# A change to a kernel

A Trainium2 kernel in Tile. Each change is traced through the code before it is run; then its result is given, and at the end why.

## The inputs

From the reference program:

~~~python
kernel_name = 'mk_adj_resnorm_d2_adj_256_610800'
def setup_inputs(seed: int = 0):
    np.random.seed(seed)
    _w = jnp.asarray
    def _rec_inputs():
        import jax
        import jax.numpy as jnp
        _gk = jax.random.key(seed)
        x = -0.0005207 + 1.001 * jax.random.normal(jax.random.fold_in(_gk, 1), (8, 2048, 256), jnp.float32)
        _a = jax.random.bernoulli(jax.random.fold_in(_gk, 2), 0.0078125, (2048, 2048))
        _a = jnp.logical_or(_a, jnp.swapaxes(_a, -1, -2))
        _a = jnp.logical_or(_a, jnp.eye(2048, dtype=bool))
        adj = _a.astype(jnp.int32)
        return x, adj
    x, adj = _rec_inputs()
    def _L0_gnn_setup():
        import jax, jax.numpy as jnp
        import numpy as np
        import math
        CHUNK = 256
        NUM_HEADS = 4
        EPS = 1e-05
        key = jax.random.key(seed)
        ks = jax.random.split(key, 12)
        B, N, F = (4, 2048, 256)
        x = jax.random.normal(ks[0], (B, N, F), dtype=jnp.float32)
        adj_matrix = jax.random.randint(ks[1], (N, N), 0, 2, dtype=jnp.int32)
        s = 1.0 / math.sqrt(F)
        Wq = jax.random.normal(ks[2], (F, F), dtype=jnp.float32) * s
        bq = jnp.zeros((F,), dtype=jnp.float32)
        Wk = jax.random.normal(ks[3], (F, F), dtype=jnp.float32) * s
        bk = jnp.zeros((F,), dtype=jnp.float32)
        Wv = jax.random.normal(ks[4], (F, F), dtype=jnp.float32) * s
        bv = jnp.zeros((F,), dtype=jnp.float32)
        Wo = jax.random.normal(ks[5], (F, F), dtype=jnp.float32) * s
        bo = jnp.zeros((F,), dtype=jnp.float32)
        gamma = jnp.ones((F,), dtype=jnp.float32)
        beta = jnp.zeros((F,), dtype=jnp.float32)
        return {'x': x, 'adj_matrix': adj_matrix, 'Wq': Wq, 'bq': bq, 'Wk': Wk, 'bk': bk, 'Wv': Wv, 'bv': bv, 'Wo': Wo, 'bo': bo, 'gamma': gamma, 'beta': beta}
    _L0_gnn_all = _L0_gnn_setup()
    _L0_gnn_in = {k: v for k, v in _L0_gnn_all.items() if k in ('Wq', 'bq', 'Wk', 'bk', 'Wv', 'bv', 'Wo', 'bo', 'gamma', 'beta', )}
    del _L0_gnn_all
    def _L1_gnn_setup():
        import jax, jax.numpy as jnp
        import numpy as np
        B, N, IN_F = (8, 1024, 256)
        N_H, D_F = (4, 64)
        NEG_SLOPE = 0.2
        key = jax.random.key(seed)
        k1, k2, k3, k4 = jax.random.split(key, 4)
        h = jax.random.normal(k1, (B, N, IN_F), dtype=jnp.float32)
        adj = jax.random.randint(k2, (N, N), 0, 2, dtype=jnp.int32)
        W = jax.random.normal(k3, (IN_F, N_H * D_F), dtype=jnp.float32) * IN_F ** (-0.5)
        a = jax.random.normal(k4, (N_H, 2 * D_F), dtype=jnp.float32) * D_F ** (-0.5)
        return {'h': h, 'adj': adj, 'W': W, 'a': a}
    _L1_gnn_all = _L1_gnn_setup()
    _L1_gnn_in = {k: v for k, v in _L1_gnn_all.items() if k in ('W', 'a', )}
    del _L1_gnn_all
    return {
        "x": x,
        "adj": adj,
        "L0_gnn_Wq": _L0_gnn_in["Wq"],
        "L0_gnn_bq": _L0_gnn_in["bq"],
        "L0_gnn_Wk": _L0_gnn_in["Wk"],
        "L0_gnn_bk": _L0_gnn_in["bk"],
        "L0_gnn_Wv": _L0_gnn_in["Wv"],
        "L0_gnn_bv": _L0_gnn_in["bv"],
        "L0_gnn_Wo": _L0_gnn_in["Wo"],
        "L0_gnn_bo": _L0_gnn_in["bo"],
        "L0_gnn_gamma": _L0_gnn_in["gamma"],
        "L0_gnn_beta": _L0_gnn_in["beta"],
        "L1_gnn_W": _L1_gnn_in["W"],
        "L1_gnn_a": _L1_gnn_in["a"],
    }
~~~

## The kernel

This version passes the check below. Parts that the changes do not touch are left out, as marked.

~~~python
from contextlib import ExitStack
import concourse.bass as bass
import concourse.tile as tile
from concourse import mybir
from concourse.masks import make_identity
from concourse._compat import with_exitstack
F32 = mybir.dt.float32
BF16 = mybir.dt.bfloat16
F8 = mybir.dt.float8e4
I32 = mybir.dt.int32
I8 = mybir.dt.int8
AF = mybir.ActivationFunctionType
ALU = mybir.AluOpType
AX = mybir.AxisListType
P = 128
CH = 512
@with_exitstack
def adj_resnorm_kernel(
    ctx: ExitStack,
    tc: tile.TileContext,
    x: bass.AP,
    adj: bass.AP,
# ... lines 23 to 36 left out
):
    nc = tc.nc
    B, N, F = x.shape
    H, D = a_src.shape
    NT = N // P
    NCH = N // CH
    KC = F // P
    HP = H // 2
    D1 = D + 1
    EPS = 1e-5
    SLOPE = 0.2
    CHUNK = 256
    NK = N // CHUNK
    KT = CHUNK // P
    QT = CH // P
    CLIP = 10.0 * 8.0
    FAR = 100.0
    BANKS = (8, 8)
    PIECES = (6, 5, 5)
    assert D == 64 and KC == HP and 2 * D == P and sum(BANKS) == NT
    ROOT_F = 16.0
    assert ROOT_F * ROOT_F == F
    SQ = 32
    QS = HP * NK
    HALVES = (slice(0, D), slice(D, P))
    WHOLE = (slice(0, P),)
    SLOTS = NCH * QS
    PAIRS = SLOTS // 2
    QP = QS // 2
    UNITS = [(m, h) for m in range(len(BANKS)) for h in range(H)]
    FIRST = [sum(BANKS[:m]) for m in range(len(BANKS))]
    TILES = len(UNITS) * NT
    STEP = TILES // SLOTS
    LATE = 8
    WIDE = max(BANKS)
    AHEAD_E = 5
    AHEAD_P = 8
    ROOMS_P = 5
    LAST = 4
    n_banks = WIDE // QT
    assert TILES == STEP * SLOTS and NT % 2 == 0 and all(n == WIDE for n in BANKS)
    consts = ctx.enter_context(tc.tile_pool(name="consts", bufs=1))
    big = ctx.enter_context(tc.tile_pool(name="big", bufs=1))
    prp = ctx.enter_context(tc.tile_pool(name="prp", bufs=6))
    ep = ctx.enter_context(tc.tile_pool(name="ep", bufs=3))
    slabs = ctx.enter_context(tc.tile_pool(name="slabs", bufs=2))
    edges = ctx.enter_context(tc.tile_pool(name="edges", bufs=6))
    blocks = ctx.enter_context(tc.tile_pool(name="blocks", bufs=2))
    small = ctx.enter_context(tc.tile_pool(name="small", bufs=2))
    psA = ctx.enter_context(tc.tile_pool(name="psA", bufs=1, space=bass.MemoryType.PSUM))
    psL = ctx.enter_context(tc.tile_pool(name="psL", bufs=1, space=bass.MemoryType.PSUM))
# ... lines 88 to 99 left out
    def two_banks(shape, name):
        turn_of[0] = (turn_of[0] + 1) % 3
        return psA.tile(shape, F32, tag=f"psA{turn_of[0]}", name=name)
    def one_bank(shape, name, kind=F32):
        bank_of[0] ^= 1
        return psL.tile(shape, kind, tag=f"psL{bank_of[0]}", name=name)
    qT = big.tile([P, KC, N], F32, tag="qT", name="qT")
    kT = big.tile([P, KC, N], F32, tag="kT", name="kT")
    h1 = big.tile([P, NT, F], F32, tag="h1", name="h1")
    vaug = big.tile([P, NT, H, D1], F32, tag="vaug", name="vaug")
# ... lines 110 to 114 left out
    identb = consts.tile([P, P], BF16, tag="identb", name="identb")
    make_identity(nc, identb)
    identf = consts.tile([P, P], F32, tag="identf", name="identf")
    make_identity(nc, identf)
    def weights(ap, name):
        t = consts.tile([P, KC, F], F32, tag=name, name=name)
        nc.scalar.dma_start(out=t, in_=ap.rearrange("(c p) f -> p c f", p=P))
        return t
    def column(ap, name):
        t = consts.tile([P, KC], F32, tag=name, name=name)
        nc.scalar.dma_start(out=t, in_=ap.rearrange("(c p) -> p c", p=P))
        return t
    def row(ap, name):
        t = consts.tile([P, F], F32, tag=name, name=name)
        nc.scalar.dma_start(out=t, in_=ap.partition_broadcast(P))
        return t
# ... lines 131 to 140 left out
    w1_sb = consts.tile([P, KC, F + 2 * H], F32, tag="w1_sb", name="w1_sb")
    nc.scalar.dma_start(out=w1_sb[:, :, :F], in_=w1.rearrange("(c p) f -> p c f", p=P))
    nhalf = consts.tile([P, QT], F32, tag="nhalf", name="nhalf")
# ... lines 144 to 146 left out
    for a in (a_src, a_dst):
        a_sb = small.tile([P, F], F32, tag="acc", name="a_sb")
        nc.scalar.dma_start(out=a_sb, in_=a.rearrange("h d -> (h d)").partition_broadcast(P))
        aa.append(a_sb)
    def finish_constants():
        for k, a_sb in enumerate(aa):
            for c in range(KC):
                wa = small.tile([P, F], F32, tag="ee", name="wa")
# ... lines 155 to 175 left out
    def send():
        while outgoing:
            outgoing.pop(0)()
    pieces, slow = [], [False]
    def drip(n=1):
        while pieces and n:
            pieces.pop(0)[1]()
            n -= 1
    def post(key, transfer, dst, src):
        for k in range(QT):
            pieces.append((key, lambda k=k: transfer(out=dst(k), in_=src(k))))
        if not slow[0]:
            drip(len(pieces))
    def need(key):
        at = [k for k, piece in enumerate(pieces) if piece[0] == key]
        if at:
            drip(at[-1] + 1)
    class Masks:
        def __init__(self):
            self.pieces = [
                (QT * q + u, m) for q in range(NCH) for m in range(len(PIECES)) for u in range(QT)
            ]
            self.raw, self.bits, self.done = [], [], []
            self.next = 0
        def step(self):
            send()
            if self.next < len(self.pieces):
                t, m = self.pieces[self.next]
                n, j0 = PIECES[m], sum(PIECES[:m])
                araw = ep.tile([P, max(PIECES) * P], I32, tag="e", name="araw")
                nc.sync.dma_start(
                    out=araw[:, : n * P], in_=adj[t * P : (t + 1) * P, j0 * P : (j0 + n) * P]
                )
                self.raw.append((t, m, araw))
                self.next += 1
            if self.bits:
                t, m, ab = self.bits.pop(0)
                self.turn(t, m, ab)
            if len(self.raw) > 2 or (self.raw and self.next == len(self.pieces)):
                t, m, araw = self.raw.pop(0)
                w = PIECES[m] * P
                ab = small.tile([P, max(PIECES) * P], BF16, tag="srow", name="ab")
                nc.vector.tensor_scalar(ab[:, :w], araw[:, :w], 0, None, ALU.not_equal)
                self.bits.append((t, m, ab))
        def left(self):
            return self.next < len(self.pieces) or self.raw or self.bits
        def turn(self, t, m, ab):
# ... lines 223 to 226 left out
            clip = small.tile([P, max(PIECES), P], I8, tag="ee", name="clip")
            nc.vector.tensor_scalar(clip[:, :n], pm[:, :n], 2 * CLIP, -CLIP, ALU.mult, ALU.add)
            edge = edges.tile([P, max(PIECES), P], F8, tag="et", name="edge")
# ... lines 230 to 233 left out
            def stores():
                nc.sync.dma_start(
                    out=clipD[q][:, j0 : j0 + n, u * P : (u + 1) * P], in_=clip[:, :n]
                )
                nc.sync.dma_start(out=edgeD[mi][:, j0 : j0 + n, at : at + P], in_=edge[:, :n])
            outgoing.append(stores)
    def by_node(dram, b, g):
        return dram[b, g * CH : (g + 1) * CH, :].rearrange("(t p) f -> p t f", p=P)
    def load_x(b, g, name):
        t = blocks.tile([P, QT, F], F32, tag="xb", name=name)
        at = by_node(x, b, g)
        post((name, b, g), nc.sync.dma_start, lambda k: t[:, k, :], lambda k: at[:, k, :])
        return t
    def load_squares(dst, src):
        for c in range(src.shape[1] // P):
            for a in range(P // SQ):
                f0 = c * P + a * SQ
                nc.sync.dma_start(
                    out=dst[a * SQ : (a + 1) * SQ, c, :].rearrange("r (k s) -> r k s", s=SQ),
                    in_=src[:, f0 : f0 + SQ].rearrange("(k r) s -> r k s", r=SQ),
                )
    def load_turned(dram, b, g, name, t=None):
        if t is None:
            t = blocks.tile([P, KC, CH], F32, tag="xb", name=name)
        load_squares(t, dram[b, g * CH : (g + 1) * CH, :])
        return t
    def turned_tile(name):
        if name == "xT":
            return prp.tile([P, KC, CH], F32, tag="pr", name=name)
        return blocks.tile([P, KC, CH], F32, tag="x1T", name=name, bufs=1)
    def turned(t, name):
        dst = turned_tile(name)
        nc.vector.transpose(dst.rearrange("p c n -> p (c n)"), t.rearrange("p c n -> p (c n)"))
        return dst
    def transposed(src, name, copy=nc.scalar.copy):
        dst = turned_tile(name)
        pt = two_banks([P, KC, CH], "pt")
        for c in range(KC):
            for k in range(QT):
                nc.tensor.transpose(
                    pt[:, c, k * P : (k + 1) * P], src[:, k, c * P : (c + 1) * P], identf
                )
        copy(dst, pt)
        return dst
    def project(b, g):
        cols = slice(g * CH, (g + 1) * CH)
        st = {}
        def load():
            if b == 0:
                st["x"] = load_x(b, g, "xp")
            else:
                t = prp.tile([P, KC, CH], F32, tag="pr", name="xp") if g % 2 else None
                st["x"] = load_turned(x, b, g, "xp", t)
        def turn():
            if b:
                st["xT"] = turned(st["x"], "xT")
            else:
                st["xT"] = transposed(st["x"], "xT", nc.vector.tensor_copy)
        def linear(dst, w, bias, apart=False, between=None):
            if apart:
                pps = [one_bank([P, CH], "pp") for _ in range(KC)]
# ... lines 295 to 327 left out
        return [
# ... lines 329 to 331 left out
            values,
            lambda between=None: linear(qT, wq_sb, bq_sb, b > 0 and g == NCH - 1, between),
        ]
    where = [(s // QS, s % QS // NK, s % NK) for s in range(SLOTS)]
    slab_of, probs, raws, accs = {}, {}, {}, {}
    spare = [1]
    def load_slab(p):
        q, hp, c = where[2 * p]
        slab = slabs.tile([P, 2 * KT, CH], I8, tag="slab", name="slab")
        nc.sync.dma_start(out=slab, in_=clipD[q][:, KT * c : KT * (c + 2), :])
        slab_of[p] = slab
    def unit(s, u):
# ... lines 344 to 358 left out
    def evict(s, u, ps):
        k = s % 2 * KT + u
        if spare and k >= KT:
            at = (s // 2 % 2 * KT + k - KT) * QT
            pr = h1[:, at : at + QT, :].rearrange("p (k t) f -> p k (t f)", k=2)
        else:
            pr = prp.tile([P, 2, CH], F32, tag="pr", name="pr")
        row = slab_of[s // 2][:, s % 2 * KT + u, :]
        nc.vector.scalar_tensor_tensor(
            pr,
            ps,
            -CLIP,
            row.unsqueeze(1).to_broadcast([P, 2, CH]),
            op0=ALU.max,
            op1=ALU.min,
        )
        probs.setdefault(s, []).append(pr)
    def units_of(p):
        return [(s, u) for s in (2 * p, 2 * p + 1) for u in range(KT)]
    def burst(p):
        us = units_of(p)
        pss = [unit(*us[k]) for k in range(3)]
        evict(*us[0], pss[0])
        pss.append(unit(*us[3]))
        return list(zip(us, pss))[1:]
    def exps(s, u):
        pr = probs[s][u]
        nc.scalar.activation(pr, pr, AF.Exp, scale=0.125)
    def product(s):
        q, hp, c = where[s]
        raws[s] = small.tile([P, 2, QT, D1], F32, tag="raw", name="raw")
# ... lines 390 to 405 left out
    def normalize(s, engine=nc.gpsimd):
        q, hp, c = where[s]
        raw = raws.pop(s)
        del probs[s]
        rd = small.tile([P, 2, QT, 1], F32, tag="rd", name="rd")
        nc.vector.reciprocal(rd, raw[:, :, :, D:D1])
        if c == 0:
            accs[q, hp] = small.tile([P, QT, 2, D], F32, tag="acc", name="acc")
        accv = accs[q, hp].rearrange("p t k d -> p k t d")
        part = accv
        if c:
            part = small.tile([P, 2, QT, D], F32, tag="part", name="part", bufs=1)
        engine.tensor_mul(part, raw[:, :, :, :D], rd.to_broadcast([P, 2, QT, D]))
        if c:
            engine.tensor_add(accv, accv, part)
    sums = {}
    def send_context(b, q, hp):
        acc = accs.pop((q, hp))
        cols = slice(hp * P, (hp + 1) * P)
        nc.scalar.dma_start(
            out=by_node(ctxD, b, q)[:, :, cols], in_=acc.rearrange("p t k d -> p t (k d)")
        )
    def load_context(b, q, hp):
        t = small.tile([P, 1, CH], F32, tag="ctx", name="ctx", bufs=1)
        load_squares(t, ctxD[b, q * CH : (q + 1) * CH, hp * P : (hp + 1) * P])
        sums[q, hp] = t
    def turn_context(q, hp):
        nc.vector.transpose(qT[:, hp, q * CH : (q + 1) * CH], sums.pop((q, hp))[:, 0, :])
    def context(q, hp):
        acc = accs.pop((q, hp))
        pt = two_banks([P, CH], "pt")
        for i in range(QT):
            nc.tensor.transpose(
                pt[:, i * P : (i + 1) * P], acc[:, i].rearrange("p k d -> p (k d)"), identf
            )
        nc.scalar.copy(qT[:, hp, q * CH : (q + 1) * CH], pt)
    class Norm:
        def __init__(self, src, name):
            self.src, self.name = src, name
            self.mv = small.tile([P, QT, 2], F32, tag="mv", name="mv_" + name, bufs=3)
        def stats(self, ks, beside=False):
            sts = []
            for k in ks:
                st = small.tile([P, 6], F32, tag="st", name="st_" + self.name, bufs=4)
                nc.vector.bn_stats(st, self.src[:, k, :])
                sts.append(st)
            for k, st in zip(ks, sts):
                nc.vector.bn_aggr(self.mv[:, k, :], st)
            if ks[-1] == QT - 1:
                self.rs = small.tile([P, QT], F32, tag="rs", name="rs_" + self.name, bufs=3)
                self.off = small.tile([P, QT], F32, tag="off", name="off_" + self.name, bufs=3)
                engine = nc.gpsimd if beside else nc.vector
                engine.tensor_scalar(self.rs, self.mv[:, :, 1], EPS, None, ALU.add)
                engine.tensor_scalar(self.off, self.mv[:, :, 0], -1.0, None, ALU.mult)
                nc.gpsimd.tensor_tensor(self.rs, self.rs, nhalf, ALU.pow)
                nc.gpsimd.tensor_mul(self.off, self.off, self.rs)
        def sums(self, ks):
            for k in ks:
                junk = small.tile([P, F], BF16, tag="junk", name="junk", bufs=1)
                nc.scalar.activation(
                    junk,
                    self.src[:, k, :],
                    AF.Copy,
                    scale=-1.0 / (F * ROOT_F),
                    accum_out=self.mv[:, k, 0:1],
                )
        def squares(self, ks):
            for k in ks:
                junk = small.tile([P, F], BF16, tag="junk", name="junk", bufs=1)
                nc.scalar.activation(
                    junk,
                    self.src[:, k, :],
                    AF.Square,
                    scale=1.0 / ROOT_F,
                    bias=self.mv[:, k, 0:1],
                    accum_out=self.mv[:, k, 1:2],
                )
        def factors(self):
            self.rs = small.tile([P, QT], F32, tag="rs", name="rs_" + self.name, bufs=3)
            self.off = small.tile([P, QT], F32, tag="off", name="off_" + self.name, bufs=3)
            nc.vector.tensor_scalar(self.rs, self.mv[:, :, 1], EPS, None, ALU.add)
            nc.vector.tensor_scalar(self.off, self.mv[:, :, 0], ROOT_F, None, ALU.mult)
            nc.gpsimd.tensor_tensor(self.rs, self.rs, nhalf, ALU.pow)
            nc.gpsimd.tensor_mul(self.off, self.off, self.rs)
        def apply(self, dst):
            for k in range(QT):
                nc.scalar.activation(
                    dst[:, k, :],
                    self.src[:, k, :],
                    AF.Identity,
                    bias=self.off[:, k : k + 1],
                    scale=self.rs[:, k : k + 1],
                )
    class Between:
        def __init__(self, b, g, sd, waug):
            self.b, self.g, self.sd, self.waug = b, g, sd, waug
            self.r = load_x(b, g, "xg")
            self.y = blocks.tile([P, QT, F], F32, tag="y", name="y")
        def bias(self):
            need(("xg", self.b, self.g))
            row = bo_sb.unsqueeze(1).to_broadcast([P, QT, F])
            nc.vector.tensor_add(self.r, self.r, row)
        def shift(self):
            row = beta_sb.unsqueeze(1).to_broadcast([P, QT, F])
            nc.vector.tensor_add(self.r, self.r, row)
        def output(self, us, parts=HALVES):
# ... lines 512 to 527 left out
            self.po = po
        def add(self, us):
            here = slice(us[0], us[0] + len(us))
            nc.vector.tensor_add(self.y[:, here, :], self.po, self.r[:, here, :])
            if us[0] == 0:
                self.a = Norm(self.y, "a")
        def scale(self):
            row = gamma_sb.unsqueeze(1).to_broadcast([P, QT, F])
            nc.vector.tensor_mul(self.y, self.y, row)
        def again(self):
            nc.vector.tensor_add(self.y, self.y, self.r)
            self.b2 = Norm(self.y, "b")
        def finish(self):
            self.b2.apply(self.y)
            nc.scalar.dma_start(out=by_node(x1D, self.b, self.g), in_=self.y)
        def load(self, t=None):
            self.t = load_turned(x1D, self.b, self.g, "x1t", t)
        def turn(self):
            self.x1T = turned(self.t, "x1T")
        def turn_all(self):
            self.x1T = transposed(self.y, "x1T")
        def values(self, us, parts=HALVES):
# ... lines 550 to 568 left out
    every = tuple(range(QT))
    FIRST_OF = {
# ... lines 571 to 574 left out
    MIDDLE_OF = {
# ... lines 576 to 580 left out
    FINALLY_OF = {
# ... lines 582 to 585 left out
    LAST_OF = {
# ... lines 587 to 589 left out
    NEXT_MIDDLE = {
# ... lines 591 to 595 left out
    NEXT_FINALLY = {
# ... lines 597 to 600 left out
    NEXT_LAST = {
# ... lines 602 to 604 left out
    def factors(b, sd, waug):
        s, d = sd[:, :H, :], sd[:, H:, :]
        top = small.tile([P, H], F32, tag="top", name="top")
        topb = top.unsqueeze(2).to_broadcast([P, H, NT])
        ed = small.tile([P, H, NT], F32, tag="ed", name="ed", bufs=1)
        gd = small.tile([P, H, NT], F32, tag="gd", name="gd")
        st = {}
        banks = one_bank if b + 1 < B else two_banks
        def most():
            nc.vector.tensor_reduce(top, d, AX.X, ALU.max)
            pt = banks([P, CH], "pt")
            nc.tensor.transpose(pt[:H, :P], top, identf)
            st["most"] = small.tile([H, 1], F32, tag="most", name="most")
            nc.vector.tensor_reduce(st["most"], pt[:H, :P], AX.X, ALU.max)
        def spread():
            pb = banks([P, CH], "pb")
            nc.tensor.matmul(
                pb[:, :H],
                lhsT=st["most"].to_broadcast([H, P]),
                rhs=identf[:H, :H],
                start=True,
                stop=True,
            )
            nc.vector.tensor_copy(top, pb[:, :H])
            nc.vector.tensor_add(s, s, topb)
            nc.vector.tensor_scalar(s, s, FAR, None, ALU.min)
            nc.scalar.activation(s, s, AF.Exp, scale=1.0 - SLOPE)
            nc.vector.tensor_sub(d, d, topb)
            nc.vector.tensor_scalar(d, d, -FAR, None, ALU.max)
            nc.scalar.activation(ed, d, AF.Exp)
            nc.scalar.activation(gd, d, AF.Exp, scale=SLOPE - 1.0)
        def rows():
            pr = banks([P, CH], "pr1")
            nc.tensor.transpose(pr[: H * NT, :P], s.rearrange("p h t -> p (h t)"), identf)
            flat = small.tile([H * NT, P], F32, tag="flat", name="flat", bufs=1)
            st["flat"] = flat
            nc.scalar.copy(flat, pr[: H * NT, :P])
            nc.scalar.dma_start(out=rowD[b].rearrange("h (t p) -> (h t) p", p=P), in_=flat)
            nc.gpsimd.tensor_copy(waug[:, :, :, D], ed.rearrange("p h t -> p t h"))
            for h in range(H if b + 1 < B else 1):
                weigh(h)
        def weigh(h):
            nc.gpsimd.tensor_mul(
                waug[:, :, h, :D],
                waug[:, :, h, :D],
                ed[:, h, :].unsqueeze(2).to_broadcast([P, NT, D]),
            )
        def first_row(dst):
            for t in range(WIDE):
                nc.tensor.matmul(
                    dst[:, t * P : (t + 1) * P],
                    lhsT=identf[: H * NT, t : t + 1].to_broadcast([H * NT, P]),
                    rhs=st["flat"],
                    start=True,
                    stop=True,
                )
        return gd, [most, spread, rows, weigh, first_row]
    class Layer1:
        def __init__(self, b, gd, waug):
            self.b, self.gd, self.waug = b, gd, waug
            self.made = self.used = 0
            self.rows, self.edge, self.e = {}, {}, {}
            self.tail, self.held = [], []
            self.room = ep, "e"
            self.alone = b == B - 1
            self.masks = {}
            self.begun, self.lifted = 0, {}
        def begin(self):
            if self.alone:
                self.load_masks(1)
            else:
                for k in range(AHEAD_E):
                    self.load_edge(k)
        def load_masks(self, m):
            pool, tag = ((big, "vaug"), (blocks, "waug"))[m]
            self.masks[m] = pool.tile([P, NT, WIDE * P], F8, tag=tag, name="et")
            if m == 0:
                for k in range(QT):
                    self.load_part(m, k)
        def load_part(self, m, k):
            js = slice(k * NT // QT, (k + 1) * NT // QT)
            nc.sync.dma_start(out=self.masks[m][:, js, :], in_=edgeD[m][:, js, :])
        def start(self, first_row=None):
            if not self.alone:
                self.load_row(0)
            else:
                self.lifted[0] = psA.tile([P, WIDE * P], F32, tag="psA0", name="rowp")
                first_row(self.lifted[0])
                self.rows[0] = psA.tile([P, WIDE * P], F32, tag="psA1", name="rowa")
                first_row(self.rows[0])
                self.ngd = small.tile([P, H, NT], F32, tag="ngd", name="ngd", bufs=1)
                nc.vector.tensor_scalar(self.ngd, self.gd, -1.0, None, ALU.mult)
        def load_row(self, n):
            if n < len(UNITS):
                m, h = UNITS[n]
                srow = small.tile([P, WIDE * P], F32, tag="srow", name="srow")
# ... lines 701 to 709 left out
        def lift(self, n):
            if n < len(UNITS):
                self.lifted[n] = psA.tile([P, WIDE * P], F32, tag=f"psA{n % 2}", name="rowp")
                nc.scalar.copy(self.lifted[n], self.rows[n])
        def load_edge(self, k):
            n, j = k // NT, k % NT
            if n < len(UNITS):
                m, _ = UNITS[n]
                et = edges.tile([P, WIDE * P], F8, tag="et", name="et")
                nc.sync.dma_start(out=et, in_=edgeD[m][:, j, :])
                self.edge[k] = et
        def mask(self, k):
            if self.alone:
                return self.masks[UNITS[k // NT][0]][:, k % NT, :]
            return self.edge.pop(k)
        def by_pool(self, k):
            return self.alone and k % 3 == 2
        def make_ahead(self, k):
            while self.begun < min(k + AHEAD_P + 1, TILES):
# ... lines 729 to 734 left out
                if t // 3 % ROOMS_P < 3:
                    e = ep.tile([P, WIDE * P], F32, tag="e", name="e")
                else:
                    e = blocks.tile([P, WIDE * P], F32, tag="y", name="e")
# ... lines 739 to 743 left out
        def make(self):
            if self.made == TILES:
                return
            k = self.made
            n, j = k // NT, k % NT
            _, h = UNITS[n]
            if j == (1 if self.alone else NT // 2):
                self.load_row(n + 1)
            self.made += 1
            if not self.alone:
                drip()
                if j == 0:
                    need(("row", self.b, n))
                self.load_edge(k + AHEAD_E)
                pool, tag = self.room
                e = pool.tile([P, WIDE * P], F32, tag=tag, name="e")
                row = self.rows[n]
            else:
                if j == NT // 2:
                    self.lift(n + 1)
                self.make_ahead(k)
                if self.by_pool(k):
                    return
                e = prp.tile([P, WIDE * P], F32, tag="pr", name="e")
                row = self.lifted[n]
            nc.vector.scalar_tensor_tensor(
                e,
                row,
                self.gd[:, h, j : j + 1],
                self.mask(k),
                op0=ALU.max,
                op1=ALU.mult,
            )
            self.e[k] = e
        def use(self):
            k = self.used
            n, j = k // NT, k % NT
            m, h = UNITS[n]
            if j == 0:
                if self.alone and n % 2:
                    pa = psA.tile([P, n_banks, CH], F32, tag="psA2", name="pa")
                    self.pa = [
                        pa[:, i, : QT * D1].rearrange("p (q d) -> p q d", d=D1)
                        for i in range(n_banks)
                    ]
                else:
                    self.pa = [
                        psL.tile([P, QT, D1], F32, tag=f"psL{i}", name="pa")
                        for i in range(n_banks)
                    ]
            e = self.e.pop(k)
            def products(e, j, tiles):
                for i in tiles:
                    for z in range(2):
                        nc.tensor.matmul(
                            self.pa[i // QT][z * D : (z + 1) * D, i % QT, :],
                            lhsT=e[:, i * P + z * D : i * P + (z + 1) * D],
                            rhs=self.waug[:, j, h, :],
                            start=(j == 0 and i % QT == 0),
                            stop=(j == NT - 1 and i % QT == QT - 1),
                            skip_group_check=True,
                        )
            if self.alone and k >= TILES - LAST:
                products(e, j, range(QT))
                self.held.append((e, j))
                if k == TILES - 1:
                    for each in self.held:
                        products(*each, range(QT, BANKS[m]))
            else:
                products(e, j, range(BANKS[m]))
            self.used += 1
            if j == NT - 1 and not (self.b == B - 1 and n == len(UNITS) - 1):
                raw = small.tile([P, WIDE, D1], F32, tag="sums", name="sums", bufs=1)
                for i, pa in enumerate(self.pa):
                    nc.scalar.copy(raw[:, i * QT : (i + 1) * QT, :], pa)
                self.tail.append(self.close(n, raw, self.pa))
        def rest(self, steps):
            for _ in range(steps):
                if self.tail and next(self.tail[0], None) is None:
                    self.tail.pop(0)
        def close(self, u, raw, pas):
# ... lines 825 to 829 left out
            dn = small.tile([P, n, 1], F32, tag="dn", name="dn")
            if self.alone:
                for i, pa in enumerate(pas):
                    k = slice(i * QT, (i + 1) * QT)
                    nc.vector.tensor_scalar(dn[:, k, :], pa[:, :, D:D1], 1e-30, None, ALU.max)
            else:
                nc.vector.tensor_scalar(dn, raw[:, :, D:D1], 1e-30, None, ALU.max)
            nc.vector.reciprocal(dn, dn)
            yield 1
            if self.alone:
                v = raw[:, :, :D]
                nc.gpsimd.tensor_mul(v, v, dn.to_broadcast([P, n, D]))
            for k in range(n):
                if k == n // 2:
                    yield 1
                if not self.alone:
# ... lines 846 to 848 left out
            ee = small.tile([P, n, D], F32, tag="ee", name="ee")
# ... lines 850 to 863 left out
        def step(self):
            self.rest(1 + (len(self.tail) > 1))
            for _ in range(STEP):
                self.make()
                self.use()
    class Close:
        def __init__(self, b, g, home):
            self.b, self.g = b, g
            self.h = h1[:, QT * g : QT * (g + 1), :]
            if len(home) == 3:
                pool, tag, bufs = home
                self.x = pool.tile([P, QT, F], F32, tag=tag, name="x1g", bufs=bufs)
            else:
                room, k = home
                at = k % 2 * QT * F
                self.x = room[:, k // 2, at : at + QT * F].rearrange("p (t f) -> p t f", f=F)
            at = by_node(x1D, b, g)
            post(
                ("x1g", b, g),
                nc.sync.dma_start,
                lambda k: self.x[:, k, :],
                lambda k: at[:, k, :],
            )
        def add(self, engine=nc.vector):
            need(("x1g", self.b, self.g))
            engine.tensor_add(self.h, self.h, self.x)
            self.n = Norm(self.h, "c")
        def finish(self):
            o = self.x
            self.n.apply(o)
            to = by_node(out, self.b, self.g)
            outgoing.append(
                lambda: post(
                    ("out", self.b, self.g),
                    nc.sync.dma_start,
                    lambda k: to[:, k, :],
                    lambda k: o[:, k, :],
                )
            )
        def add_most(self):
            f = slice(0, (H - 1) * D)
            nc.gpsimd.tensor_add(self.h[:, :, f], self.h[:, :, f], self.x[:, :, f])
        def last(self, pa):
            f = slice((H - 1) * D, F)
            dn = small.tile([P, QT, 1], F32, tag="dn", name="dn")
            nc.vector.tensor_scalar(dn, pa[:, :, D:D1], 1e-30, None, ALU.max)
            nc.vector.reciprocal(dn, dn)
            hh = small.tile([P, QT, D], F32, tag="raw", name="hh")
            nc.vector.tensor_mul(hh, pa[:, :, :D], dn.to_broadcast([P, QT, D]))
            ee = small.tile([P, QT, D], F32, tag="ee", name="ee")
            nc.scalar.activation(ee, hh, AF.Exp)
            hp = small.tile([P, QT, D], F32, tag="acc", name="hp")
# ... lines 916 to 935 left out
    HOME = (blocks, "xb", 2)
    HOME_Y = (blocks, "y", 2)
    class Closing:
        def __init__(self, b, table):
            self.b, self.table, self.of = b, table, {}
        def do(self, s, *kinds):
# ... lines 942 to 992 left out
    CLOSING = {
# ... lines 994 to 1002 left out
        8: [(2, "factors"), (2, "finish")],
        9: [(3, "sums")],
        10: [(3, "squares")],
        11: [(3, "factors"), (3, "finish")],
    }
    CLOSING_EARLY = {
        20: [(0, "load", qT, 0)],
        22: [(0, "add"), (0, "sums")],
        23: [(0, "squares")],
        24: [(1, "load", qT, 2), (0, "factors"), (0, "finish")],
        26: [(1, "add"), (1, "sums")],
        27: [(1, "squares")],
        28: [(1, "factors")],
        31: [(1, "finish")],
    }
    CLOSING_ALONE = {
        0: [(2, "load", kT, 2)],
        3: [(3, "load", kT, 3)],
        10: [(2, "pool")],
        13: [(3, "pool")],
        14: [(2, "stats")],
# ... lines 1024 to 1026 left out
    ENDING = {
# ... lines 1028 to 1039 left out
    lower = None
    for b in range(B):
        waug = blocks.tile([P, NT, H, D1], F32, tag="waug", name="waug")
        sd = small.tile([P, 2 * H, NT], F32, tag="sd", name="sd", bufs=1)
# ... lines 1044 to 1047 left out
        if closing:
            closing.do(-1, "load")
        group = before = None
        for p in range(PAIRS):
            s0, s1 = 2 * p, 2 * p + 1
            q, i = p // QP, p % QP
            along = lower if b + 1 < B or s0 < SLOTS - LATE else None
            more = p + 1 < PAIRS
            slow[0] = bool(along) and more
            if not slow[0]:
                drip(len(pieces))
            def hook(now, later):
                if group and i in now:
                    now[i](group)
                if before and i in later:
                    later[i](before)
# ... lines 1064 to 1067 left out
            if p == PAIRS - 2 and b + 1 < B:
                turns = [project(b + 1, g) for g in range(NCH)]
                turns[0].pop(0)()
            ending = b + 1 == B and not more
            if ending:
                last = Between(b, NCH - 1, sd, waug)
# ... lines 1074 to 1089 left out
            else:
                if more:
                    evict(*waiting[1][0], waiting[1][1])
                    exps(*us[2])
                if not lower and masks.left():
                    masks.step()
            if ending:
                lower.make()
            hook(MIDDLE_OF, NEXT_MIDDLE)
            for each in closings:
                each.do(p, "add", "factors")
            if i == 2 and q:
                turn_context(q - 1, 1)
# ... lines 1103 to 1112 left out
            if along:
                normalize(s0)
                if more:
                    for us_ps in waiting[1:]:
                        evict(*us_ps[0], us_ps[1])
            elif more:
                evict(*waiting[2][0], waiting[2][1])
                exps(*us[3])
            if i == 0 and q:
                send_context(b, q - 1, 1)
            if i == QP // 2:
                send_context(b, q, 0)
            if along:
                if more:
                    exps(*us[2])
# ... lines 1128 to 1130 left out
                along.use()
                along.make()
                along.use()
            elif ending:
                lower.use()
                group.again()
                normalize(s0, nc.vector)
            else:
                normalize(s0)
                if not lower and masks.left() and (p < QP - 2 or p % 2 == 0):
                    masks.step()
            if p == PAIRS - 1 and not ending:
# ... lines 1143 to 1154 left out
        before = group
        gd, fs = factors(b, sd, waug)
        group = None
        def begin():
            nonlocal group
            group = Between(b, NCH - 1, sd, waug) if b + 1 < B else last
        def ctx():
            context(NCH - 1, 1)
        coming = Layer1(b, gd, waug)
        spare.clear()
        parts = WHOLE if b + 1 < B else HALVES
        def start_next():
            for us, ps in burst(0):
                evict(*us, ps)
        def group_shift():
            group.shift()
        early = [
# ... lines 1172 to 1174 left out
            lambda: before.load(ep.tile([P, KC, CH], F32, tag="e", name="x1t") if b + 1 < B else None),
# ... lines 1176 to 1179 left out
        steps = [
            lambda: group.bias(),
            lambda: group.output(every, parts),
            lambda: group.add(every),
            lambda: (group.shift(), group.a.stats(every)),
            lambda: group.a.apply(group.y),
# ... lines 1186 to 1191 left out
        if b + 1 < B:
# ... lines 1193 to 1196 left out
            order += [steps[5], k2, steps[6], early[5], early[6], steps[7], coming.begin, v2, t3]
            order += [lambda: [load_slab(p) for p in range(2)], steps[8], steps[9]]
            order += [lambda: k3(fs[0]), fs[1], lambda: q2(fs[2]), coming.start, v3, start_next]
            order += [lambda: [exps(*us) for us in units_of(0)], q3, coming.make, coming.make]
        else:
            lower.room = prp, "pr"
            M, U, R = lower.make, lower.use, lambda: lower.rest(1)
            order = [begin, U, U, ctx, early[0], steps[0], steps[1], early[2], steps[2]]
            order += [lambda: group.a.stats(every), before.turn_all, lambda: coming.load_masks(0)]
            order += [group_shift, M, M, U, steps[4], early[5], U, early[6], M]
            order += [steps[5], U, M, M, R, U, M, U, steps[6], R, steps[7], M, M, U, steps[8], R]
            order += [U, steps[9], M, R, M, M, U, U, R, fs[0], M, U, fs[1], M, U, fs[2], lambda: coming.start(fs[4])]
            done = sum(p is U for p in order) + 1, sum(p is M for p in order) + 1
            order += [R, M, U] * (LATE * STEP - done[0])
            assert LATE * STEP - done[0] >= LATE * STEP - 2 - done[1]
        for piece in order:
            send()
            piece()
        send()
        undone = lower.tail if lower else []
        lower = coming
# ... lines 1218 to 1238 left out
def kernel(**inputs):
# ... lines 1240 to 1242 left out
    def pick(name):
        return np.asarray(inputs[name])
    D = pick("L1_gnn_a").shape[1] // 2
# ... lines 1246 to 1264 left out
    for name, a in given.items():
        a = np.ascontiguousarray(a)
        arrays[f"in_{name}_dram"] = a
        args.append(
            nc.dram_tensor(f"in_{name}_dram", a.shape, mybir.dt.from_np(a.dtype), kind="ExternalInput").ap()
        )
    o = nc.dram_tensor("out_0_dram", given["x"].shape, F32, kind="ExternalOutput").ap()
# ... lines 1272 to 1276 left out
~~~

## The check

Each version is built for the chip and then run in the instruction-level simulator with its race detector on. The run must end, and the outputs must be finite and agree with the reference within bounds. A version can fail by a data race, a semaphore race, a deadlock, NaN or inf, wrong values, a read of memory that it has not written, or a refusal by the build. The simulator fills memory that was never written with NaN and refuses most reads of bytes that still belong to an earlier tile. Tile gives a tile its slot at its first write; tiles of one tag take their slots in the order in which the code first writes them, while other ready work may be reordered; a deadlock over slots is found when the kernel is built. The race detector takes semaphore waits and drains, with what follows from them, as order. Queue order serves between TensorE's matmuls and transposes, except in the row-tile case below; on another engine it does not order a compute instruction's write after an earlier compute instruction's read, whatever the distance. It also counts as data races, when nothing orders them, two engines on one PSUM bank and 32-partition quadrant, reads included; two matmuls from different row tiles of one tiling mode into one bank and quadrant; and two Pool instructions in which different Q7 cores both read or both write the same 16 partitions, the cores being counted from each operand's start partition. A wait on an engine's compute instruction covers its earlier compute instructions. Most reads of SBUF or PSUM bytes last written under another tensor's name are refused, padding included.

## Change 1, to the kernel above

~~~diff
--- before.py
+++ after.py
@@ -67,7 +67,7 @@
     FIRST = [sum(BANKS[:m]) for m in range(len(BANKS))]
     TILES = len(UNITS) * NT
     STEP = TILES // SLOTS
-    LATE = 8
+    LATE = 12
     WIDE = max(BANKS)
     AHEAD_E = 5
     AHEAD_P = 8
@@ -239,8 +239,9 @@
             outgoing.append(stores)
     def by_node(dram, b, g):
         return dram[b, g * CH : (g + 1) * CH, :].rearrange("(t p) f -> p t f", p=P)
-    def load_x(b, g, name):
-        t = blocks.tile([P, QT, F], F32, tag="xb", name=name)
+    def load_x(b, g, name, t=None):
+        if t is None:
+            t = blocks.tile([P, QT, F], F32, tag="xb", name=name)
         at = by_node(x, b, g)
         post((name, b, g), nc.sync.dma_start, lambda k: t[:, k, :], lambda k: at[:, k, :])
         return t
@@ -334,7 +335,7 @@
         ]
     where = [(s // QS, s % QS // NK, s % NK) for s in range(SLOTS)]
     slab_of, probs, raws, accs = {}, {}, {}, {}
-    spare = [1]
+    spare, lone = [1], []
     def load_slab(p):
         q, hp, c = where[2 * p]
         slab = slabs.tile([P, 2 * KT, CH], I8, tag="slab", name="slab")
@@ -361,6 +362,8 @@
         if spare and k >= KT:
             at = (s // 2 % 2 * KT + k - KT) * QT
             pr = h1[:, at : at + QT, :].rearrange("p (k t) f -> p k (t f)", k=2)
+        elif lone and k == KT:
+            pr = lone[s // 2 % 2]
         else:
             pr = prp.tile([P, 2, CH], F32, tag="pr", name="pr")
         row = slab_of[s // 2][:, s % 2 * KT + u, :]
@@ -480,11 +483,11 @@
                     bias=self.mv[:, k, 0:1],
                     accum_out=self.mv[:, k, 1:2],
                 )
-        def factors(self):
+        def factors(self, engine=nc.vector):
             self.rs = small.tile([P, QT], F32, tag="rs", name="rs_" + self.name, bufs=3)
             self.off = small.tile([P, QT], F32, tag="off", name="off_" + self.name, bufs=3)
-            nc.vector.tensor_scalar(self.rs, self.mv[:, :, 1], EPS, None, ALU.add)
-            nc.vector.tensor_scalar(self.off, self.mv[:, :, 0], ROOT_F, None, ALU.mult)
+            engine.tensor_scalar(self.rs, self.mv[:, :, 1], EPS, None, ALU.add)
+            engine.tensor_scalar(self.off, self.mv[:, :, 0], ROOT_F, None, ALU.mult)
             nc.gpsimd.tensor_tensor(self.rs, self.rs, nhalf, ALU.pow)
             nc.gpsimd.tensor_mul(self.off, self.off, self.rs)
         def apply(self, dst):
@@ -497,9 +500,9 @@
                     scale=self.rs[:, k : k + 1],
                 )
     class Between:
-        def __init__(self, b, g, sd, waug):
+        def __init__(self, b, g, sd, waug, room=None):
             self.b, self.g, self.sd, self.waug = b, g, sd, waug
-            self.r = load_x(b, g, "xg")
+            self.r = load_x(b, g, "xg", room)
             self.y = blocks.tile([P, QT, F], F32, tag="y", name="y")
         def bias(self):
             need(("xg", self.b, self.g))
@@ -665,7 +668,7 @@
             self.made = self.used = 0
             self.rows, self.edge, self.e = {}, {}, {}
             self.tail, self.held = [], []
-            self.room = ep, "e"
+            self.room, self.extra = (ep, "e"), []
             self.alone = b == B - 1
             self.masks = {}
             self.begun, self.lifted = 0, {}
@@ -756,7 +759,10 @@
                     need(("row", self.b, n))
                 self.load_edge(k + AHEAD_E)
                 pool, tag = self.room
-                e = pool.tile([P, WIDE * P], F32, tag=tag, name="e")
+                if self.extra:
+                    e = self.extra.pop(0)
+                else:
+                    e = pool.tile([P, WIDE * P], F32, tag=tag, name="e")
                 row = self.rows[n]
             else:
                 if j == NT // 2:
@@ -766,11 +772,13 @@
                     return
                 e = prp.tile([P, WIDE * P], F32, tag="pr", name="e")
                 row = self.lifted[n]
+            def like(t):
+                return t if len(e.shape) == 2 else t.rearrange("p (c n) -> p c n", c=e.shape[1])
             nc.vector.scalar_tensor_tensor(
                 e,
-                row,
+                like(row),
                 self.gd[:, h, j : j + 1],
-                self.mask(k),
+                like(self.mask(k)),
                 op0=ALU.max,
                 op1=ALU.mult,
             )
@@ -792,12 +800,17 @@
                         for i in range(n_banks)
                     ]
             e = self.e.pop(k)
+            def block(e, i, z):
+                if len(e.shape) == 2:
+                    return e[:, i * P + z * D : i * P + (z + 1) * D]
+                at = i % QT * P + z * D
+                return e[:, i // QT, at : at + D]
             def products(e, j, tiles):
                 for i in tiles:
                     for z in range(2):
                         nc.tensor.matmul(
                             self.pa[i // QT][z * D : (z + 1) * D, i % QT, :],
-                            lhsT=e[:, i * P + z * D : i * P + (z + 1) * D],
+                            lhsT=block(e, i, z),
                             rhs=self.waug[:, j, h, :],
                             start=(j == 0 and i % QT == 0),
                             stop=(j == NT - 1 and i % QT == QT - 1),
@@ -836,13 +849,14 @@
                 nc.vector.tensor_scalar(dn, raw[:, :, D:D1], 1e-30, None, ALU.max)
             nc.vector.reciprocal(dn, dn)
             yield 1
-            if self.alone:
+            by_pool = self.alone or (self.b == B - 2 and u > len(UNITS) - 3)
+            if by_pool:
                 v = raw[:, :, :D]
                 nc.gpsimd.tensor_mul(v, v, dn.to_broadcast([P, n, D]))
             for k in range(n):
                 if k == n // 2:
                     yield 1
-                if not self.alone:
+                if not by_pool:
                     v = raw[:, k, :D]
                     nc.scalar.activation(v, v, AF.Copy, scale=dn[:, k, :])
             yield 1
@@ -1006,14 +1020,12 @@
         11: [(3, "factors"), (3, "finish")],
     }
     CLOSING_EARLY = {
-        20: [(0, "load", qT, 0)],
-        22: [(0, "add"), (0, "sums")],
-        23: [(0, "squares")],
-        24: [(1, "load", qT, 2), (0, "factors"), (0, "finish")],
-        26: [(1, "add"), (1, "sums")],
-        27: [(1, "squares")],
-        28: [(1, "factors")],
-        31: [(1, "finish")],
+        20: [(0, "load", qT, 0), (1, "load", qT, 2)],
+        21: [(0, "add"), (0, "sums")],
+        22: [(1, "add"), (0, "squares")],
+        23: [(0, "factors"), (0, "finish"), (1, "sums")],
+        26: [(1, "squares")],
+        27: [(1, "factors"), (1, "finish")],
     }
     CLOSING_ALONE = {
         0: [(2, "load", kT, 2)],
@@ -1052,6 +1064,17 @@
             s0, s1 = 2 * p, 2 * p + 1
             q, i = p // QP, p % QP
             along = lower if b + 1 < B or s0 < SLOTS - LATE else None
+            if b + 1 == B and not along:
+                lone[:] = [
+                    qT[:, 0, : 2 * CH].rearrange("p (k n) -> p k n", k=2),
+                    h1[:, :QT, :].rearrange("p (k t) f -> p k (t f)", k=2),
+                ]
+                if p == PAIRS - 4:
+                    lower.extra = [
+                        h1[:, QT : 2 * QT, :].rearrange("p t f -> p (t f)"),
+                        qT[:, 1, : 2 * CH],
+                        qT[:, :, 2 * CH : 3 * CH],
+                    ]
             more = p + 1 < PAIRS
             slow[0] = bool(along) and more
             if not slow[0]:
@@ -1070,7 +1093,8 @@
                 turns[0].pop(0)()
             ending = b + 1 == B and not more
             if ending:
-                last = Between(b, NCH - 1, sd, waug)
+                room = kT[:, 0, : QT * F].rearrange("p (t f) -> p t f", f=F)
+                last = Between(b, NCH - 1, sd, waug, room)
             hook(FIRST_OF, {})
             if i == QP - 1 and q > 1:
                 turn_context(q, 0)
@@ -1094,6 +1118,8 @@
                 if not lower and masks.left():
                     masks.step()
             if ending:
+                last.bias()
+                lower.room = prp, "pr"
                 lower.make()
             hook(MIDDLE_OF, NEXT_MIDDLE)
             for each in closings:
@@ -1118,6 +1144,9 @@
             elif more:
                 evict(*waiting[2][0], waiting[2][1])
                 exps(*us[3])
+                if lone and p >= PAIRS - 5:
+                    lower.rest(1)
+                    lower.make()
             if i == 0 and q:
                 send_context(b, q - 1, 1)
             if i == QP // 2:
@@ -1133,7 +1162,6 @@
                 along.use()
             elif ending:
                 lower.use()
-                group.again()
                 normalize(s0, nc.vector)
             else:
                 normalize(s0)
@@ -1199,16 +1227,17 @@
             order += [lambda: k3(fs[0]), fs[1], lambda: q2(fs[2]), coming.start, v3, start_next]
             order += [lambda: [exps(*us) for us in units_of(0)], q3, coming.make, coming.make]
         else:
-            lower.room = prp, "pr"
             M, U, R = lower.make, lower.use, lambda: lower.rest(1)
-            order = [begin, U, U, ctx, early[0], steps[0], steps[1], early[2], steps[2]]
-            order += [lambda: group.a.stats(every), before.turn_all, lambda: coming.load_masks(0)]
-            order += [group_shift, M, M, U, steps[4], early[5], U, early[6], M]
-            order += [steps[5], U, M, M, R, U, M, U, steps[6], R, steps[7], M, M, U, steps[8], R]
-            order += [U, steps[9], M, R, M, M, U, U, R, fs[0], M, U, fs[1], M, U, fs[2], lambda: coming.start(fs[4])]
-            done = sum(p is U for p in order) + 1, sum(p is M for p in order) + 1
-            order += [R, M, U] * (LATE * STEP - done[0])
-            assert LATE * STEP - done[0] >= LATE * STEP - 2 - done[1]
+            b2 = lambda: before.b2
+            order = [begin, U, U, U, ctx, before.again, M, lambda: b2().sums(every), U, steps[1], M]
+            order += [steps[2], lambda: group.a.stats(every), lambda: b2().squares(every)]
+            order += [lambda: b2().factors(nc.gpsimd), U, U, U, M, U, M, U, early[2], steps[4]]
+            order += [before.turn_all, lambda: coming.load_masks(0), group_shift, M, U, early[5], early[6]]
+            order += [steps[5], M, U, R, M, U, M, U, R, steps[6], M, U, steps[7], M, U, R, M, U, steps[8]]
+            order += [M, U, steps[9], R, M, U, M, U, R, M, U, fs[0], M, U, fs[1], M, U, fs[2], U]
+            order += [lambda: coming.start(fs[4])]
+            assert sum(p is U for p in order) + 1 == LATE * STEP
+            assert sum(p is M for p in order) + 2 + 1 + 4 >= LATE * STEP
         for piece in order:
             send()
             piece()
~~~

### Trace

1. Hunks in order.
   - LATE goes from 8 to 12.
   - load_x takes a destination.
   - `lone` sends one of a pair's four tiles to qT or h1.
   - Norm.factors takes an engine, and Between takes a room.
   - Layer1 gains `extra`, `like` and `block`.
   - close scales on Pool for late units of batch B-2.
   - CLOSING_EARLY moves earlier.
   - The last batch sets `lone` and `extra`.
   - The last Between sits in kT, with bias moved into the ending.
   - Four makes and rests are added, and `group.again()` moves out of the ending.
   - The final order is rewritten.

2. Sizes: NT=16, NCH=4, QS=16, SLOTS=64, PAIRS=32, QP=8, TILES=128, STEP=2. With LATE=12, `s0 < SLOTS - LATE` gives p<26, so pairs 26 to 31 run without along. By then 104 tiles are used, and 106 made by the two leading `coming.make` calls. Part of the along body is left out; the new assert's `+ 2` agrees with that lead.

3. Do the counts hold?
   - U by order line: 3+1, 0, 5, 1, 6, 7, which is 23. Adding 1 gives 24 = LATE*STEP.
   - M: 2, 0, 2, 1, 6, 6, which is 17. 17+2+1+4 = 24.
   - The four added makes are at p=27, 28, 29 and 30, because `p >= PAIRS - 5` sits under `elif more`.
   - The ending makes one and uses one.
   - Both asserts pass, and made ends at 128.

4. Where do tiles 104 to 111 live? ep has 3 slots for "e". 104 and 105 hold two and the make at p=27 takes the third with 106. `lower.extra` is filled at p=28, so 107, 108 and 109 go to h1[:, 4:8], qT[:, 1, :1024] and qT[:, :, 1024:1536]. The ending sets the room to prp before making 110, and its use consumes 104. Then U,U,U consumes 105, 106 and 107 before M makes 111. No make precedes its slot's release by more than the pool allows: prp has 6 slots, and pair 31 holds three, since its fourth tile is in `lone`. The product calls are partly left out.

5. Are the shapes legal? The 3-D extra is [P,2,512]; `like` turns row and mask [P,1024] into [P,2,512], and `block` reads e[:, i // QT, i % QT * P + z * D], the same element order. The 2-D views of h1 and qT are contiguous within a partition. All are SBUF f32 operands for VectorE and TensorE.

6. Does `lone` overwrite live data? The in-loop evicts appear to serve the next pair. At p=26 the k==2 tile of pair 27 goes to lone[1] = h1[:, :4]. h1 tiles 0 to 3 belong to group 0 of batch 6, whose finish is now at p=23. lone[0] = qT[:, 0, :1024] is group 0's x and output staging, first overwritten for pair 28 at p=27. Its output transfer is queued in `outgoing`, so a send must come before. The send in the pair loop is on a line left out; the printed lines do not place it. If it is emitted, as the staging tiles of the other batches also need, Tile's tracking orders the later write after the DMA's read.

7. Group 1: h1[:, 4:8] is read by finish at p=27 and overwritten by the make of 107 at p=28. Its output staging qT[:, 1, :1024] is overwritten by 108 at p=29. The code order is right, subject to the same unseen send.

8. Is qT dead there? The group 1 load into qT[:, 1, :1024] moves from p=24 to p=20. Those columns hold contexts for q=0 and 1, half hp=1. The old code already overwrote half hp=0 of the same columns at p=20, and a group's output contracts both halves. qT[:, :, 1024:1536], the q=2 context, is overwritten at p=30, that is i=6. By the same indices group 1's output was over at i=4, so group 2's is over at p=28.

9. kT[:, 0, :1024] as the last residual: pair 31 has hp=1, and hp=0 queries ended with pair 27. The load is a DMA that Tile orders after PE's reads. `last.bias()` calls `need` first, and slow is false, so the pieces are issued at once. steps[0] is gone from the order, so the bias is added once. CLOSING_ALONE's printed rooms are kT 2 and 3, in kT[:, 1].

10. Is norm b2 still right? `before.again` now runs first and creates b2. sums accumulates -mean/16; squares accumulates (x/16 - mean/16)², the variance. factors gives off = 16·(-mean/16)·rs. Pool reads only SBUF there. The order omits early[0] and keeps early[2], left out, in the finish position before turn_all. The first writes of mv, b2 and then a, follow code order with three slots.

11. CLOSING_EARLY: unit 3 ends at tile 63, p=15, and h1 tiles 0 to 7 need its tail. Two rests a pair give eight by p=19, before add at 21 and 22. The order for group 1 is load 20, add 22, sums 23, squares 26, factors 27, finish 27, complete and in sequence.

12. Pool scaling in close: b == B-2 and u>5 means units 6 and 7. v is raw[:, :, :D] in SBUF and dn is [P,n,1] broadcast. The ScalarE scaling is skipped by the same flag, so nothing is scaled twice.

13. Does the single `sums` slot deadlock? Unit 5 closes at tile 95, p=23; pairs 24 and 25 give four rests and p=27 to 30 four more, eight in all before tile 111. Unit 6 closes at U number 7, and five R follow before the last U writes unit 7's raw. Old order: 7 rests. Visible yields take three; ee begins by the fourth. Whether raw's last read falls within five depends on lines left out of close; nothing printed shows it does not.

14. PSUM: two_banks users ctx, output, turn_all and fs run one after another with their copies. psL stays with lower's pa until the last U, and `coming.start` takes psA0 and psA1 after it. No new sharing of a bank appears.

15. Weighing: counts, shapes, liveness and statistics close. The riskiest new access is tile 108 over group 1's output staging in qT; finish at p=27 precedes it in code, but the send is on a hidden line. The five rests are second, and would show as a build deadlock. The forecast is a pass.

Verdict before the run: it passes the check (chance of passing: 69 in 100).

### Result

The version passed the check. It also gave the right result on a Trainium2 chip.

## Why change 1 passed

A near version deadlocked:

~~~text
DeadlockException: Deadlock detected!
Tile sums_55124 (needed by I-55125, InstTensorCopy from kernel.py::831) is waiting for a slot of tag 'sums' (without tag= or offset=, a tile's tag is its name) of pool 'small' (bufs=1); all of that tag's slots are held by sums_53631.
Tile pa_55131 (needed by I-55133, InstMatmult from kernel.py::811) is waiting for a slot of tag 'psL0' of pool 'psL' (bufs=1); all of that tag's slots are held by pa_53725.
[cut]
~~~

From that version to this one:

~~~diff
--- before.py
+++ after.py
@@ -1146,4 +1146,5 @@
                 exps(*us[3])
                 if lone and p >= PAIRS - 5:
+                    lower.rest(1)
                     lower.make()
             if i == 0 and q:
~~~

The tightest place is the one-slot tag "sums" (`tag="sums", name="sums", bufs=1`). Each unit's raw copy needs that slot, so the last read of raw in `close` of the previous unit, driven by `rest`, must not be held behind work that waits for the next copy. In the last batch, no `along.step()` style rest runs in pairs 26 to 31, because `along` is None there. The added line `lower.rest(1)` under `if lone and p >= PAIRS - 5:` runs at p = 27, 28, 29 and 30, so up to four more generator steps are taken on the pending unit 5 close before unit 6 ends at tile 111.

The near version lacks only that line. Its message says a sums tile, needed by an InstTensorCopy, waits while another sums tile holds the slot, and that a matmul waits for psL0, held by an earlier pa. That fits a pending close whose last reads of raw come later in code order, though the lines of `close` that would show them are left out: the copy out of PSUM cannot start, and the psL0 accumulators stay held. Which units the two tiles belong to is likely 5 and 6; the message does not name them. Tile's slot order, one of the rules at work here, comes from the message and the check's terms. The added rests keep the slot free in time.

The trace in hindsight. Step 13 decided it: it put the one-slot `sums` tag and the four added rests at p=27 to 30 together, and the near version's deadlock is on that tag. The result settles its doubt about five later rests, which rested on left-out lines of `close`, and the unseen send of steps 6 and 7, so far as a simulator pass and a chip run go. Step 4's "the make at p=27 takes the third with 106" recounts correctly: 106 made, numbered 0 to 105. Steps 2, 4, 6, 11 and 13 lean on left-out lines or a guess for the loop's calls; the two rests a pair of steps 11 and 13 are among them.

To carry over. When work is moved past the loop that drove a generator's closing steps, count the steps taken before the next write to each one-slot tag that the generator still reads.
